# A change to a kernel

A Trainium2 kernel in raw Bass. Each change is traced through the code before it is run; then its result is given, and at the end why.

## The inputs

From the reference program:

~~~python
kernel_name = 'mk_seq_postln_d1_jaxref_r8_17b564'
~~~

The reference program's inputs, by name, type and shape:

~~~text
L0_attn_x: float32 [16, 512, 128]
L0_attn_Wz: float32 [128, 256]
L0_attn_Win: float32 [128, 648]
L0_attn_Wzg: float32 [256, 512]
L0_attn_Wout: float32 [512, 128]
L0_attn_dt_bias: float32 [8]
L0_attn_A_log: float32 [8]
L0_attn_D_param: float32 [8]
L0_ffn_P_w: float32 [64, 128]
L0_ffn_U1: float32 [12, 64]
L0_ffn_U2: float32 [12, 64]
L0_ffn_U3: float32 [12, 64]
L0_ffn_W1: float32 [12, 512, 128]
L0_ffn_W2: float32 [12, 128, 512]
L0_ffn_b2: float32 [12, 128]
~~~

## The kernel

This version passes the check below. Parts that the changes do not touch are left out, as marked.

~~~python
from contextlib import ExitStack
import numpy as np
import concourse.bass as bass
from concourse import mybir
F32 = mybir.dt.float32
F32R = mybir.dt.float32r
I32 = mybir.dt.int32
U32 = mybir.dt.uint32
ALU = mybir.AluOpType
ACT = mybir.ActivationFunctionType
AX = mybir.AxisListType
P = 128
D = 128
NB, T = 16, 512
NC = T // P
H, HD, NS = 8, 64, 64
NQ = H // 2
DI = H * HD
DZ = 2 * D
NK = DZ // P
E, TOPK = 12, 3
HID = 512
NH = HID // P
NG = E * D // T
EG = E // NG
NR = 3
DTROW = 64
DWROW = 32
GROUPS = (2, 2, 2, 2, 2, 2, 2, 2)
GR = len(GROUPS)
FIRST = tuple(sum(GROUPS[:g]) for g in range(GR + 1))
GB = max(GROUPS)
TT = GB * NC
WP = 2 * HID
ROUND = 1.5 * 2.0 ** 23
def tiles_of(g):
    return -(-((TOPK * GROUPS[g] * T + E * (P - 1)) // P) // 4) * 4
TG = max(tiles_of(g) for g in range(GR))
QUADS = [tiles_of(g) // 4 for g in range(GR)]
TILE0 = [sum(tiles_of(k) for k in range(g)) for g in range(GR + 1)]
XGL, HST, HBL, XPS, IDX, DWN, XQ = 2, 2, 2, 2, 3, 6, 2
LOROW = 32
LN_EPS = 1e-5
MIX_USES = (
# ... lines 45 to 57 left out
MIX_USE = {u[0]: n for n, u in enumerate(MIX_USES)}
NX = 3
class Product:
    def __init__(self, sem, name, counts, step=1):
        self.sem, self.name, self.step = sem, name, step
        self.before = [sum(counts[:u]) for u in range(len(counts) + 1)]
        self.done = 0
    def value(self, u, k=None):
        if u < 0:
            return 0
        return (self.before[u + 1] if k is None else self.before[u] + k) * self.step
def layer_program(nc, x, Wz, Win, Wzg, Wout, dt_bias, A_log, D_param, P_w, U1T, U2T, U3T, W1T, W2T, b2, out):
    ctx = ExitStack()
    with ctx:
        at = {}
        def sb(name, shape, dt=F32):
            at[name] = nc.sbuf_base
            return ctx.enter_context(nc.sbuf_tensor(name, shape, dt))
        def over(name, shape, dt, offset):
            return nc.alloc_sbuf_tensor_at(name, shape, dt, offset=offset)
# ... lines 78 to 100 left out
        CT = sb("CT", [P, T])
# ... lines 102 to 118 left out
        Xde = Wt[:, :, :].rearrange("p a b -> p (a b)")[:, 0:(NC - 1) * DI].rearrange("p (c n) -> p c n", c=NC - 1)
        silu_hi = over("silu_hi", [P, NK, T], F32R, at["S"])
        silu_lo = [over("silu_lo0", [P, T], F32R, at["ctd"])[:, :], over("silu_lo1", [P, T], F32R, at["yt"])[:, :]]
        x1g = sb("x1g", [P, GB, NC, D])
        x1T = yt[:, :]
# ... lines 124 to 154 left out
        zeros = arena[:, 6 * T:8 * T]
        xgl = [arena[:, i * T:(i + 1) * T].rearrange("p (j d) -> p j d", j=4) for i in range(XGL)]
        hst = [arena[:, (2 + i) * T:(3 + i) * T] for i in range(HST)]
        hbl = [arena[:, (4 + i) * T:(5 + i) * T] for i in range(HBL)]
# ... lines 159 to 163 left out
        xs = nc.dram_tensor("xs", (TG * P, D), F32, kind="Internal").ap()
        hs = [nc.dram_tensor(f"hs{i}", (TG * P, HID), F32, kind="Internal").ap() for i in range(2)]
        xbs = nc.dram_tensor("xbs", (NB, T, D), F32, kind="Internal").ap()
        xb = [ctx.enter_context(nc.psum_tensor(f"mix_bank{n}", [P, T], F32)) for n in range(NX)]
        turn_bank = ctx.enter_context(nc.psum_tensor("turn_bank", [P, T], F32))
        tp = [turn_bank[:, i * 2 * P:(i + 1) * 2 * P] for i in range(2)]
        hbank = ctx.enter_context(nc.psum_tensor("in_bank", [P, T], F32))
        yb = [ctx.enter_context(nc.psum_tensor(f"out_bank{n}", [P, T], F32)) for n in range(2)]
        rb = ctx.enter_context(nc.psum_tensor("row_bank", [P, T], F32))
        prods = {}
        def product(name, n, step=1):
            prods[name] = Product(ctx.enter_context(nc.semaphore(name)), name, [n] * NB, step)
        def group_product(name, counts, step=1):
            prods[name] = Product(ctx.enter_context(nc.semaphore(name)), name, counts, step)
        for name, n in dict(
# ... lines 179 to 184 left out
            ps_rank=1, rk_v=1, rk=1, run=1, ps_dwT=1, dwT=1, ps_b2=1, xb=1,
            gelu=NC, ps_tg=NC, g_hi=NC, g_lo=NC, ps_y=NC * NG, comb=NC * (E + 1), ln2_v=7, ln2_s=2, o=1,
        ).items():
            product(name, n)
        product("x_in", 1, 16)
        pairs_in = [2 * sum(QUADS)]
        tiles = [tiles_of(g) for g in range(GR)]
        for name, counts in dict(
            run_v=[n - 1 for n in GROUPS], ps_cnt=[1] * GR, pos_v=[12] * GR, pos=[1] * GR, tab_v=[3] * GR, tab=[1] * GR,
            scaled=[n * NC * TOPK for n in GROUPS], ps_tx=pairs_in, x_hi=pairs_in, x_lo=pairs_in, ps_h=tiles, h_out=tiles,
        ).items():
            group_product(name, counts)
        sems = {n: ctx.enter_context(nc.semaphore("set_" + n)) for n in
# ... lines 198 to 201 left out
        def wait(eng, name, b, k=None):
            p = prods[name]
            v = p.value(b, k)
            seen = waited.setdefault(id(eng), {})
            if v <= 0 or seen.get(name, 0) >= v:
                return
            seen[name] = v
            eng.wait_ge(p.sem, v)
        def landed(eng, name, n, size, each=1):
            if n < 0:
                return
            slot = f"{name}{n % size}"
            v = 16 * each * (n // size + 1)
            seen = waited.setdefault(id(eng), {})
            if seen.get(slot, 0) >= v:
                return
            seen[slot] = v
            eng.wait_ge(sems[slot], v)
        def alone(eng):
            eng.nop(nofuse=True)
        def sig(name, ins):
            p = prods[name]
            p.done += 1
            ins.then_inc(p.sem, p.step)
        def link(eng, name, b, ins, count):
            count[0] += 1
            sig(name, ins)
            wait(eng, name, b, count[0])
        def mm3(ps, pairs, start=True, stop=True, before=lambda j: None):
            last = None
            n = len(pairs)
            for j, (s_hi, s_lo, m_hi, m_lo) in enumerate(pairs):
                before(j)
                nc.tensor.matmul(ps, s_hi, m_hi, start=start and j == 0, stop=False)
                nc.tensor.matmul(ps, s_hi, m_lo, start=False, stop=False)
                last = nc.tensor.matmul(ps, s_lo, m_hi, start=False, stop=stop and j == n - 1)
            return last
        def mix_bank(b, use):
            n = MIX_USE[use]
            if n >= NX:
                before, owner = n - NX, b
            else:
                before, owner = max(m for m in range(len(MIX_USES)) if m % NX == n), b - 1
            _, reader, k = MIX_USES[before]
            wait(nc.tensor, reader, owner, k)
            return xb[n % NX]
        def bank_of(use):
            return xb[MIX_USE[use] % NX]
        tok = lambda c: slice(c * P, (c + 1) * P)
        PE, DVE, AC, PO, SP = nc.tensor, nc.vector, nc.scalar, nc.gpsimd, nc.sync
        NW = 2 * E
        CASTS = 9 + NC
        RING = 4
# ... lines 255 to 257 left out
        def w_tile(k):
            if k < E:
                return W1T[:, k, :], w1v[:, k, 0, :], w1v[:, k, 1, :], ring[:, k % RING, :]
            kc, g = divmod(k - E, NG)
            cols = slice(g * T, (g + 1) * T)
            return W2T[kc * P:(kc + 1) * P, cols], w2_hi[:, kc, cols], w2_lo[:, kc, cols], ring[:, k % RING, :]
# ... lines 264 to 354 left out
        def neg_a_ready(eng):
            if eng is AC:
                AC.wait_ge(sems["decay_par"], 48)
                AC.activation(neg_a[:, :], neg_a[:, :], ACT.Exp).then_inc(sems["alog"], 1)
            if eng is DVE:
                DVE.wait_ge(sems["alog"], 1)
                DVE.tensor_scalar(neg_a[:, :], neg_a[:, :], -1.0, None, ALU.mult).then_inc(sems["chain"], 1)
        def router_product(eng):
            if eng is PE:
                PE.wait_ge(sems["small"], 16 * 6)
                PE.wait_ge(sems["pad"], 2)
                PE.matmul(rb[:, 0:NR * E], pw, ut[:, 0:NR * E], start=True, stop=True).then_inc(sems["ps_r"], 1)
            if eng is DVE:
                DVE.wait_ge(sems["ps_r"], 1)
                DVE.tensor_copy(router[:, :], rb[:, 0:NR * E]).then_inc(sems["router"], 1)
        def split_expert_weights(eng, ks):
            for k in ks:
                _, hi, lo, landing = w_tile(k)
                if eng is AC:
                    AC.wait_ge(sems[f"ring{k % RING}"], 16 * (k // RING + 1))
                    AC.copy(hi, landing).then_inc(sems["w_hi"], 1)
                if eng is (PO, DVE)[k % 2]:
                    eng.wait_ge(sems["w_hi"], k + 1)
                    eng.tensor_tensor(lo, landing, hi.bitcast(F32), ALU.subtract).then_inc(sems[f"w_lo{k % 2}"], 1)
        def expert_weights_ready(eng):
            if eng in (PE, DVE, AC, SP, PO):
                eng.wait_ge(sems["w_lo0"], NW // 2)
                eng.wait_ge(sems["w_lo1"], NW // 2)
                eng.wait_ge(sems["w_hi"], NW)
            if eng is PE:
                eng.wait_ge(sems["router"], 1)
# ... lines 386 to 427 left out
                def step(ins):
                    link(PO, "dt_v", b, ins, n)
                    alone(PO)
# ... lines 431 to 466 left out
        def mix_load_next(eng, b):
            if eng is SP:
                wait(SP, "ps_xT", b)
                wait(SP, "x1", b)
                sig("x_in", SP.dma_start(x_in[:, :, :], x_rows(b + 1)))
        def x_rows(b):
            return x[b].rearrange("(c p) d -> p c d", p=P)
# ... lines 474 to 532 left out
        RATES, RATES_LO = slice(0, H), slice(LOROW, LOROW + H)
        CUM, CUM_LO = slice(DTROW, DTROW + H), slice(DTROW + LOROW, DTROW + LOROW + H)
        def inner(rows, sl):
            return rows[sl, :].rearrange("p (c t) -> p c t", c=NC)[:, :, 1:P]
# ... lines 537 to 579 left out
        def mix_scores(eng, b):
# ... lines 581 to 598 left out
            if eng is PO:
                for c in range(NC - 1):
                    wait(PO, "ends", b)
                    wait(PO, "rk", b - 1)
                    wait(PO, "wgt", b - 1)
                    if b and place(b)[1] == 0:
                        wait(PO, "pos", place(b)[0] - 1)
                        wait(PO, "tab", place(b)[0] - 1)
# ... lines 607 to 611 left out
        def mix_states(eng, b):
            N = NQ * HD
            place = (("st01", 0, 1), ("st01", N, 1), ("st2", 0, 2))
            if eng is PE:
                for c, (use, at, _) in enumerate(place):
                    if c != 1:
                        wait(PE, "Xde", b, 2 if c == 0 else 3)
                        ps = mix_bank(b, use)
                    xv = Xde[:, c, :].rearrange("p (q j n) -> p j q n", j=2, n=HD)
                    for j in range(2):
                        last = PE.matmul(ps[j * NS:(j + 1) * NS, at:at + N].rearrange("p (q n) -> p q n", n=HD),
                                         B_tok[:, c, :], xv[:, j], start=True, stop=True)
                    if c > 0:
                        sig("ps_st", last)
            if eng is DVE:
                for c, (use, at, k) in enumerate(place):
                    ps = bank_of(use)[:, at:at + N]
                    wait(DVE, "ps_st", b, k)
                    wait(DVE, "ps_yq", b - 1)
                    wait(DVE, "ps_zg", b)
                    if c == 0:
                        sig("state", DVE.tensor_copy(S[:, 0, :], ps))
                    else:
                        wait(DVE, "state", b, c)
                        sig("st_tmp", DVE.tensor_tensor(
# ... lines 637 to 640 left out
        def mix_decay(eng, b, h):
            q, j = divmod(h, 2)
            W = Wt[:, q % 2, j * T:(j + 1) * T]
            if eng is PE:
# ... lines 645 to 658 left out
        def mix_from_start(eng, b, q):
# ... lines 660 to 665 left out
            if eng is DVE:
                wait(DVE, "ps_decb", b, q + 1)
                wait(DVE, "BC", b)
                wait(DVE, "ps_zg", b)
                wait(DVE, "ps_yq", b if q >= 2 else b - 1, q - 1 if q >= 2 else None)
                sig("ctd", DVE.tensor_tensor(ctd[:, q % 2, :], bank_of(f"decb{q}")[:, 0:cols], CT[:, P:T], ALU.mult))
        def mix_y(eng, b, q):
            if eng is PE:
# ... lines 674 to 677 left out
                for c in range(NC):
                    for j in range(2):
                        h = 2 * q + j
                        at = j * T + c * P
                        PE.matmul(ps[j * HD:(j + 1) * HD, tok(c)], Xd[:, c, h * HD:(h + 1) * HD],
                                  Wt[:, q % 2, at:at + P], start=False, stop=False)
                wait(PE, "state", b)
                wait(PE, "ctd", b, q + 1)
# ... lines 686 to 697 left out
        def mix_out(eng, b):
            if eng is PE:
                wait(PE, "gated", b)
                ps = mix_bank(b, "out")
                for c in range(NC):
                    for q in range(NQ):
                        last = PE.matmul(ps[:, tok(c)], zg[:, q, tok(c)], wout[:, q, :], start=(q == 0), stop=(q == NQ - 1))
                sig("ps_out", last)
            if eng is DVE:
                wait(DVE, "ps_out", b)
                sig("v", DVE.tensor_tensor(x_in[:, :, :], bank_of("out")[:, :].rearrange("p (c d) -> p c d", c=NC),
                                           x_in[:, :, :], ALU.add))
# ... lines 710 to 744 left out
        def place(b):
            g = max(k for k in range(GR) if FIRST[k] <= b)
            return g, b - FIRST[g]
        def route_norm(eng, b):
            if eng is DVE:
                wait(DVE, "v", b)
            norm_stats(eng, b, "ln1", x_in)
            g, s = place(b)
            norm_apply(eng, b, "ln1", x_in, x1g[:, s, :, :], "x1", lambda: wait(DVE, "scaled", g - 1, TOPK * NC * (s + 1)))
# ... lines 754 to 767 left out
        def route_logits(eng, b):
            g, s = place(b)
            if eng is PE:
                wait(PE, "x1T", b)
                for c in range(NC):
                    last = PE.matmul(rb[:, c * P:c * P + NR * E], x1T[:, tok(c)], router[:, :], start=True, stop=True)
                sig("ps_lg", last)
            if eng is AC:
                wait(AC, "ps_lg", b)
                wait(AC, "dwr", b - 1)
                sig("lg", AC.copy(lg[:, :, :].rearrange("p (c r) e -> p c (r e)", c=NC),
                                  rb[:, :].rearrange("p (c n) -> p c n", c=NC)[:, :, 0:NR * E]))
        def route_weights(eng, b):
            g, s = place(b)
            G = NC * NR
# ... lines 783 to 829 left out
        def route_rank(eng, b):
# ... lines 831 to 845 left out
            if eng is DVE:
# ... lines 847 to 855 left out
                if s == 0:
                    wait(DVE, "ps_cnt", g - 1)
                    sig("run", DVE.tensor_reduce(run[:, :], by_expert, AX.X, ALU.add))
                else:
                    sig("run_v", DVE.tensor_reduce(run_new[:, :], by_expert, AX.X, ALU.add))
                    wait(DVE, "run_v", g, s)
                    wait(DVE, "run", b - 1)
                    sig("run", DVE.tensor_tensor(run[:, :], run[:, :], run_new[:, :], ALU.add))
        def route_rows(eng, b):
            if eng is PE:
                wait(PE, "dwr", b)
                wait(PE, "rk", b)
                alone(PE)
                for c in range(NC):
                    last = PE.transpose(rb[0:DWROW, tok(c)], dwpad[:, c, :], ident[:, :])
                sig("ps_dwT", last)
            if eng is AC:
                wait(AC, "ps_dwT", b)
                sig("dwT", AC.copy(dwT[:, :], rb[0:DWROW, :]))
# ... lines 875 to 888 left out
        def positions(eng, g):
            b = FIRST[g + 1] - 1
            nt = GROUPS[g] * NC
            if eng is PE:
# ... lines 893 to 898 left out
                def back(buf, by):
                    return buf[:, 8 - by:8 - by + E]
# ... lines 901 to 918 left out
                                             base[:, :].unsqueeze(1).to_broadcast([P, nt, E]), ALU.mult)
                link(DVE, "pos_v", g, last, n)
                link(DVE, "pos_v", g, DVE.tensor_reduce(pos_s[:, :, 0:nt], pos_e[:, :, 0:nt, :], AX.X, ALU.add), n)
                gathered(DVE, g - IDX)
                sig("pos", DVE.tensor_tensor(idx[:, g % IDX, :, 0:nt], pos_s[:, :, 0:nt], rk[:, :, 0:nt], ALU.add))
                m = [0]
                link(DVE, "tab_v", g, DVE.tensor_tensor(tab_e, iota_e[0:1, :].unsqueeze(2).to_broadcast([1, TG, E]),
                                                        cum_b[0:1, pad].unsqueeze(1).to_broadcast([1, TG, E]), ALU.is_ge), m)
                link(DVE, "tab_v", g, DVE.tensor_reduce(tab_f[:, :], tab_e, AX.X, ALU.add), m)
                link(DVE, "tab_v", g, DVE.tensor_scalar(tab_f[:, :], tab_f[:, :], float(E - 1), None, ALU.min), m)
                wait(DVE, "ps_h", g - 2)
                sig("tab", DVE.tensor_scalar(tab[:, g % 2, :], tab_f[:, :], float(WP), None, ALU.mult))
        def gathered(eng, g):
            if g >= 0:
                for n in range(FIRST[g + 1] * NC - HBL, FIRST[g + 1] * NC):
                    landed(eng, "hbl", n, HBL, TOPK)
        def slot_of(g, k, t):
            return bass.IndirectOffsetOnAxis(ap=idx[:, g % IDX, k, t:t + 1], axis=0)
        CLEARS = -(-TG // 8)
        def clear_slots(eng, n):
            if eng is SP:
                if n == 0:
                    SP.wait_ge(sems["zero_set"], 1)
                r0, r1 = n * 8 * P, min((n + 1) * 8 * P, TG * P)
                SP.dma_start(xs[r0:r1, :].rearrange("(j p) d -> p j d", p=P),
                             zeros[:, 0:r1 - r0].rearrange("p (j d) -> p j d", d=D)).then_inc(sems["zeroed"], 16)
        def zeroed(eng):
            eng.wait_ge(sems["zeroed"], 16 * CLEARS)
        def scale_x(eng, g, t):
            s = FIRST[g] * NC + t
            if eng is AC:
                if t == 0:
                    wait(AC, "x1", FIRST[g + 1] - 1)
                    wait(AC, "wgt", FIRST[g + 1] - 1)
                landed(AC, "xps", s - XPS, XPS, TOPK)
                for k in range(TOPK):
                    sig("scaled", AC.activation(xps[:, s % XPS, k, :], x1g[:, t // NC, t % NC, :], ACT.Copy, scale=wgt[:, k, t:t + 1]))
        def scatter_x(eng, g, t):
            s = FIRST[g] * NC + t
            if eng is PO:
                if t == 0:
                    wait(PO, "pos", g)
                    if g == 0:
                        zeroed(PO)
                    else:
                        for q in range(QUADS[g - 1] - XGL, QUADS[g - 1]):
                            landed(PO, "xgl", sum(QUADS[:g - 1]) + q, XGL)
                wait(PO, "scaled", g, TOPK * (t + 1))
                for k in range(TOPK):
                    PO.indirect_dma_start(out=xs[:, :], out_offset=slot_of(g, k, t), in_=xps[:, s % XPS, k, :],
                                          in_offset=None).then_inc(sems[f"xps{s % XPS}"], 16)
        def load_slots(eng, g, q):
            n = sum(QUADS[:g]) + q
            if eng is SP:
                if q == 0:
                    for s in range(FIRST[g + 1] * NC - XPS, FIRST[g + 1] * NC):
                        landed(SP, "xps", s, XPS, TOPK)
                if n >= XGL:
                    landed(SP, "xgl", n - XGL, XGL)
                    wait(SP, "ps_tx", 0, 2 * (n - XGL + 1))
                SP.dma_start(xgl[n % XGL], xs[q * T:(q + 1) * T, :].rearrange("(j p) d -> p j d", p=P)).then_inc(sems[f"xgl{n % XGL}"], 16)
        def turn_slots(eng, g, p):
            n = 2 * sum(QUADS[:g]) + p
            if eng is PE:
                landed(PE, "xgl", n // 2, XGL)
                wait(PE, "x_lo", 0, n - 1)
                for j in range(2):
                    last = PE.transpose(tp[n % 2][:, tok(j)], xgl[n // 2 % XGL][:, 2 * (n % 2) + j, :], ident[:, :])
                sig("ps_tx", last)
        def split_slots(eng, g, p):
            n = 2 * sum(QUADS[:g]) + p
            hi, lo = xq_hi[:, n % XQ, :], xq_lo[:, n % XQ, :]
            if eng is AC:
                wait(AC, "ps_tx", 0, n + 1)
                if p >= XQ:
                    wait(AC, "ps_h", g, 2 * (p - XQ) + 2)
                else:
                    wait(AC, "ps_h", g - 1, 4 * QUADS[g - 1] + 2 * (p - XQ) + 2 if g else None)
                sig("x_hi", AC.copy(hi, tp[n % 2]))
            if eng is DVE:
                wait(DVE, "x_hi", 0, n + 1)
                sig("x_lo", DVE.tensor_tensor(lo, tp[n % 2], hi.bitcast(F32), ALU.subtract))
        def expert_in(eng, g, j):
            n = 2 * sum(QUADS[:g]) + j // 2
            if eng is PE:
                if j == 0:
                    wait(PE, "tab", g)
                at = PE.value_load(tab[0:1, g % 2, j:j + 1], min_val=0, max_val=(E - 1) * WP)
                wait(PE, "x_lo", 0, n + 1)
                wait(PE, "h_out", g - 1 if j == 0 else g, None if j == 0 else j)
                ps, hi, lo = hbank[:, :], xq_hi[:, n % XQ, tok(j % 2)], xq_lo[:, n % XQ, tok(j % 2)]
                PE.matmul(ps, hi, w1[:, bass.ds(at, HID)], start=True, stop=False)
                PE.matmul(ps, hi, w1[:, bass.ds(at + HID, HID)], start=False, stop=False)
                sig("ps_h", PE.matmul(ps, lo, w1[:, bass.ds(at, HID)], start=False, stop=True))
        def evict_in(eng, g, j):
            v = TILE0[g] + j
            if eng is AC:
                wait(AC, "ps_h", g, j + 1)
                landed(AC, "hst", v - HST, HST)
                sig("h_out", AC.copy(hst[v % HST], hbank[:, :]))
        def store_in(eng, g, j):
            v = TILE0[g] + j
            if eng is SP:
                if j == 0:
                    gathered(SP, g - 2)
                wait(SP, "h_out", g, j + 1)
                SP.dma_start(hs[g % 2][j * P:(j + 1) * P, :], hst[v % HST]).then_inc(sems[f"hst{v % HST}"], 16)
        def gather_h(eng, g, t, k):
            n = FIRST[g] * NC + t
            if eng is PO:
                if t == 0 and k == 0:
                    for v in range(TILE0[g + 1] - HST, TILE0[g + 1]):
                        landed(PO, "hst", v, HST)
                if k == 0:
                    if n >= HBL:
                        wait(PO, "ps_tg", (n - HBL) // NC, (n - HBL) % NC + 1)
                else:
                    PO.wait_ge(sems[f"hbl{n % HBL}"], 16 * (TOPK * (n // HBL) + k))
                PO.indirect_dma_start(out=hbl[n % HBL], out_offset=None, in_=hs[g % 2][:, :], in_offset=slot_of(g, k, t),
                                      compute_op=ALU.add if k else ALU.bypass).then_inc(sems[f"hbl{n % HBL}"], 16)
        def expert_gelu(eng, g, t):
            n = FIRST[g] * NC + t
            if eng is AC:
                landed(AC, "hbl", n, HBL, TOPK)
                sig("gelu", AC.activation(hbl[n % HBL], hbl[n % HBL], ACT.Gelu))
        def combined(eng, n, m):
            if n >= 0:
                wait(eng, "comb", n // NC, n % NC * (E + 1) + (m + 1) * EG)
        def turn_hidden(eng, g, t):
            n = FIRST[g] * NC + t
            if eng is PE:
                wait(PE, "gelu", n // NC, n % NC + 1)
                combined(PE, n - 1, 1)
                for k in range(NH):
                    last = PE.transpose(yb[0][:, tok(k)], hbl[n % HBL][:, tok(k)], ident[:, :])
                sig("ps_tg", last)
        def split_hidden(eng, g, t):
            n = FIRST[g] * NC + t
            b, c = divmod(n, NC)
            if eng is AC:
                wait(AC, "ps_tg", b, c + 1)
                if n:
                    wait(AC, "ps_y", (n - 1) // NC, ((n - 1) % NC + 1) * NG)
                sig("g_hi", AC.copy(gt_hi[:, :], yb[0][:, :]))
            if eng is DVE:
                wait(DVE, "g_hi", b, c + 1)
                sig("g_lo", DVE.tensor_tensor(gt_lo[:, :], yb[0][:, :], gt_hi[:, :].bitcast(F32), ALU.subtract))
        def load_acc(eng, b):
            if eng is SP:
                if b == 0:
                    zeroed(SP)
                landed(SP, "ost", b - 2, 2)
                landed(SP, "xst", b, 1)
                SP.dma_start(acc[b % 2], xbs[b].rearrange("(c p) d -> p c d", p=P)).then_inc(sems[f"accl{b % 2}"], 16)
        def expert_out(eng, g, i):
            t, m = divmod(i, NG)
            n = FIRST[g] * NC + t
            b, c = divmod(n, NC)
            w = slice(m * T, (m + 1) * T)
            if eng is PE:
                wait(PE, "g_lo", b, c + 1)
                if m != 1:
                    combined(PE, *((n - 1, 2) if m == 0 else (n, 0)))
                sig("ps_y", mm3(yb[(m + 1) % 2][:, :], [(gt_hi[:, tok(k)], gt_lo[:, tok(k)], w2_hi[:, k, w], w2_lo[:, k, w])
                                                        for k in range(NH)]))
        def combine(eng, g, i):
            t, m = divmod(i, NG)
            n = FIRST[g] * NC + t
            b, c = divmod(n, NC)
            per = E + 1
            if eng is DVE:
                if c == 0 and m == 0:
                    landed(DVE, "accl", b, 2)
                wait(DVE, "ps_y", b, c * NG + m + 1)
                for s in range(EG):
                    e = m * EG + s
                    k = c * per + e
                    ps, wt, dst = yb[(m + 1) % 2][:, s * D:(s + 1) * D], dw2[:, b % DWN, c, e:e + 1], (acc[b % 2][:, c, :], acc_odd[:, :])[e % 2]
                    if e >= 2:
                        wait(DVE, "comb", b, k - 1)
                    if e == 1:
                        sig("comb", DVE.tensor_scalar(dst, ps, wt, None, ALU.mult))
                    else:
                        sig("comb", DVE.scalar_tensor_tensor(dst, ps, wt, dst, ALU.mult, ALU.add))
                if m == NG - 1:
                    wait(DVE, "comb", b, (c + 1) * per - 1)
                    sig("comb", DVE.tensor_tensor(acc[b % 2][:, c, :], acc[b % 2][:, c, :], acc_odd[:, :], ALU.add))
                    wait(DVE, "comb", b, (c + 1) * per)
                    if c == NC - 1:
                        norm_stats(DVE, b, "ln2", acc[b % 2])
        def finish_root(eng, b):
            if eng is AC:
                norm_stats(AC, b, "ln2", acc[b % 2])
        def finish(eng, b):
            norm_apply(eng, b, "ln2", acc[b % 2], acc[b % 2], "o", lambda: None)
            if eng is SP:
                wait(SP, "o", b)
                SP.dma_start(out[b].rearrange("(c p) d -> p c d", p=P), acc[b % 2]).then_inc(sems[f"ost{b % 2}"], 16)
        HOOKS = 21
        XS, LS = 10, 13
        DS, YS = 9, 18
        def due(at, span, n):
            return range(max(0, n * at // span), max(0, min(n, n * (at + 1) // span))) if at < span else range(0)
        def share(eng, b, i):
            now = b * HOOKS + i
            for g in range(GR):
                at, span, nt = now - FIRST[g + 1] * HOOKS, HOOKS * GROUPS[g], GROUPS[g] * NC
                d2, dy = at - span - DS + 5, at - span - YS
                jobs = nt * NG
                if at < 0 or dy > span + 8:
                    continue
                lin, tiles_in = at - LS, 4 * QUADS[g]
                if lin == -2:
                    for q in range(XGL):
                        load_slots(eng, g, q)
                if lin == -1:
                    turn_slots(eng, g, 0)
                if lin == 0:
                    split_slots(eng, g, 0)
                if 1 <= lin - 1 <= tiles_in:
                    evict_in(eng, g, lin - 2)
                if 0 <= lin - 1 < tiles_in:
                    expert_in(eng, g, lin - 1)
                    p, r = divmod(lin - 1, 2)
                    if p + 1 < 2 * QUADS[g]:
                        if r == 0:
                            turn_slots(eng, g, p + 1)
                        else:
                            split_slots(eng, g, p + 1)
                            if p % 2 == 0 and p // 2 + XGL < QUADS[g]:
                                load_slots(eng, g, p // 2 + XGL)
                if 2 <= lin - 1 <= tiles_in + 1:
                    store_in(eng, g, lin - 3)
                for k in reversed(range(TOPK)):
                    for t in due(d2 - k, span, nt):
                        if t % NC == 0 and k == 0:
                            load_acc(eng, FIRST[g] + t // NC)
                        gather_h(eng, g, t, k)
                for t in due(d2 - 4, span, nt):
                    expert_gelu(eng, g, t)
                for j in due(dy - 4, span, jobs):
                    if j % (NC * NG) == NC * NG - 1:
                        finish(eng, FIRST[g] + j // (NC * NG))
                for j in due(dy - 2, span, jobs):
                    if j % (NC * NG) == NC * NG - 1:
                        finish_root(eng, FIRST[g] + j // (NC * NG))
                if dy == -1 and g == 0:
                    turn_hidden(eng, 0, 0)
                if dy == 0 and g == 0:
                    split_hidden(eng, 0, 0)
                for j in due(dy - 1, span, jobs):
                    combine(eng, g, j)
                    if j % NG == NG - 1:
                        if j < jobs - 1:
                            split_hidden(eng, g, j // NG + 1)
                        elif g + 1 < GR:
                            split_hidden(eng, g + 1, 0)
                for j in due(dy, span, jobs):
                    expert_out(eng, g, j)
                    if j % NG == NG - 1:
                        if j < jobs - 1:
                            turn_hidden(eng, g, j // NG + 1)
                        elif g + 1 < GR:
                            turn_hidden(eng, g + 1, 0)
                for t in due(at - 1, XS, nt):
                    scatter_x(eng, g, t)
                for t in due(at, XS, nt):
                    scale_x(eng, g, t)
            if HOOKS <= now < HOOKS + CLEARS:
                clear_slots(eng, now - HOOKS)
        TAIL = 2 * HOOKS * GROUPS[-1] + YS + 8
        def body(eng, b):
            more = b + 1 < NB
            mix_silu_split(eng, b)
            mix_X(eng, b, range(1, NC))
            share(eng, b, 0)
            mix_rates(eng, b)
            mix_zg(eng, b)
            share(eng, b, 1)
            mix_scores(eng, b)
            share(eng, b, 2)
            mix_states(eng, b)
            mix_decay(eng, b, 0)
            share(eng, b, 3)
            for q in range(NQ):
                mix_from_start(eng, b, q)
                mix_decay(eng, b, 2 * q + 1)
                share(eng, b, 4 + 2 * q)
                if q < NQ - 1:
                    mix_decay(eng, b, 2 * q + 2)
                mix_y(eng, b, q)
                share(eng, b, 5 + 2 * q)
            mix_out(eng, b)
            share(eng, b, 12)
            route_norm(eng, b)
            share(eng, b, 13)
            if more:
                mix_load_next(eng, b)
            route_transpose(eng, b)
            share(eng, b, 14)
            route_logits(eng, b)
            if more:
                mix_x(eng, b + 1)
            share(eng, b, 15)
            route_weights(eng, b)
            if more:
                mix_dt(eng, b + 1)
                mix_bc(eng, b + 1)
            share(eng, b, 16)
            route_rank(eng, b)
            share(eng, b, 17)
            if more:
                mix_z(eng, b + 1)
            route_rows(eng, b)
            share(eng, b, 18)
            route_b2(eng, b)
            share(eng, b, 19)
            if more:
                mix_X(eng, b + 1, [0])
            if place(b)[1] == GROUPS[place(b)[0]] - 1:
                positions(eng, place(b)[0])
            share(eng, b, 20)
        def first_body(eng, b):
            mix_x(eng, b)
            neg_a_ready(eng)
            if eng is PE:
                PE.wait_ge(sems["wbdt"], 2)
            mix_dt(eng, b)
            if eng is PE:
                PE.wait_ge(sems["cast"], 7 + NC)
            mix_bc(eng, b)
            mix_z(eng, b)
            mix_silu_split(eng, b)
            mix_X(eng, b, range(NC))
            router_product(eng)
            mix_rates(eng, b)
            mix_zg(eng, b)
            mix_scores(eng, b)
            split_expert_weights(eng, range(0, 4))
            mix_states(eng, b)
            mix_decay(eng, b, 0)
            k = 4
            for q in range(NQ):
                mix_from_start(eng, b, q)
                mix_decay(eng, b, 2 * q + 1)
                split_expert_weights(eng, range(k, k + 2))
                if q < NQ - 1:
                    mix_decay(eng, b, 2 * q + 2)
                mix_y(eng, b, q)
                split_expert_weights(eng, range(k + 2, k + 4))
                k += 4
            split_expert_weights(eng, range(k, NW))
            mix_out(eng, b)
            expert_weights_ready(eng)
            route_norm(eng, b)
            mix_load_next(eng, b)
            route_transpose(eng, b)
            route_logits(eng, b)
            mix_x(eng, b + 1)
            route_weights(eng, b)
            mix_dt(eng, b + 1)
            mix_bc(eng, b + 1)
            route_rank(eng, b)
            mix_z(eng, b + 1)
            route_rows(eng, b)
            route_b2(eng, b)
            mix_X(eng, b + 1, [0])
        def program(eng):
            waited[id(eng)] = {}
            setup(eng)
            first_body(eng, 0)
            for b in range(1, NB):
                body(eng, b)
            for now in range(NB * HOOKS, NB * HOOKS + TAIL):
                share(eng, now // HOOKS, now % HOOKS)
            if eng is SP:
                for b in range(NB - 2, NB):
                    landed(SP, "ost", b, 2)
        block = ctx.enter_context(nc.Block())
        @block.sync
        def _(eng):
            program(SP)
        @block.tensor
        def _(eng):
            program(PE)
        @block.vector
        def _(eng):
            program(DVE)
        @block.scalar
        def _(eng):
            program(AC)
        @block.gpsimd
        def _(eng):
            program(PO)
        for p in prods.values():
            assert p.done == p.before[-1] - (p.name == "x_in"), (p.name, p.done, p.before[-1])
def kernel(L0_attn_x, L0_attn_Wz, L0_attn_Win, L0_attn_Wzg, L0_attn_Wout, L0_attn_dt_bias, L0_attn_A_log,
           L0_attn_D_param, L0_ffn_P_w, L0_ffn_U1, L0_ffn_U2, L0_ffn_U3, L0_ffn_W1, L0_ffn_W2, L0_ffn_b2):
    import concourse.bacc as bacc
    from concourse.bass_utils import run_bass_kernel_spmd
    lay = np.ascontiguousarray
    w2 = np.asarray(L0_ffn_W2)
    arrays = dict(
        x=lay(L0_attn_x), Wz=lay(L0_attn_Wz), Win=lay(L0_attn_Win), Wzg=lay(L0_attn_Wzg), Wout=lay(L0_attn_Wout),
        dt_bias=lay(L0_attn_dt_bias), A_log=lay(L0_attn_A_log), D_param=lay(L0_attn_D_param), P_w=lay(L0_ffn_P_w),
        U1T=lay(np.asarray(L0_ffn_U1).T), U2T=lay(np.asarray(L0_ffn_U2).T), U3T=lay(np.asarray(L0_ffn_U3).T),
        W1T=lay(np.asarray(L0_ffn_W1).transpose(2, 0, 1)),
        W2T=lay(w2.transpose(2, 0, 1).reshape(w2.shape[2], -1)),
        b2=lay(L0_ffn_b2),
    )
    nc = bacc.Bacc("TRN2", target_bir_lowering=False, num_devices=1)
    aps = [nc.dram_tensor("in_" + k, v.shape, mybir.dt.from_np(v.dtype), kind="ExternalInput").ap() for k, v in arrays.items()]
    res = nc.dram_tensor("result", (NB, T, D), F32, kind="ExternalOutput").ap()
    layer_program(nc, *aps, res)
    r = run_bass_kernel_spmd(nc, [{"in_" + k: v for k, v in arrays.items()}], core_ids=[0])
    return r.results[0]["result"]
~~~

## The check

Each version is built for the chip and then run in the instruction-level simulator with its race detector on. The run must end, and the outputs must be finite and agree with the reference within bounds. A version can fail by a data race, a semaphore race, a deadlock, NaN or inf, wrong values, a read of memory that it has not written, or a refusal by the build. The simulator fills memory that was never written with NaN and refuses most reads of bytes that still belong to an earlier tile.

## Change 1, to the kernel above

~~~diff
--- before.py
+++ after.py
@@ -1116,39 +1116,35 @@
                 SP.dma_start(out[b].rearrange("(c p) d -> p c d", p=P), acc[b % 2]).then_inc(sems[f"ost{b % 2}"], 16)
         HOOKS = 21
         XS, LS = 10, 13
-        DS, YS = 9, 18
+        YS, AHEAD = 18, 12
         def due(at, span, n):
             return range(max(0, n * at // span), max(0, min(n, n * (at + 1) // span))) if at < span else range(0)
         def share(eng, b, i):
             now = b * HOOKS + i
             for g in range(GR):
                 at, span, nt = now - FIRST[g + 1] * HOOKS, HOOKS * GROUPS[g], GROUPS[g] * NC
-                d2, dy = at - span - DS + 5, at - span - YS
+                dy = at - span - YS
+                d2 = dy + AHEAD
                 jobs = nt * NG
                 if at < 0 or dy > span + 8:
                     continue
-                lin, tiles_in = at - LS, 4 * QUADS[g]
-                if lin == -2:
+                j, tiles_in = at - LS, 4 * QUADS[g]
+                if j == -2:
                     for q in range(XGL):
                         load_slots(eng, g, q)
-                if lin == -1:
+                if j == -1:
                     turn_slots(eng, g, 0)
-                if lin == 0:
                     split_slots(eng, g, 0)
-                if 1 <= lin - 1 <= tiles_in:
-                    evict_in(eng, g, lin - 2)
-                if 0 <= lin - 1 < tiles_in:
-                    expert_in(eng, g, lin - 1)
-                    p, r = divmod(lin - 1, 2)
-                    if p + 1 < 2 * QUADS[g]:
-                        if r == 0:
-                            turn_slots(eng, g, p + 1)
-                        else:
-                            split_slots(eng, g, p + 1)
-                            if p % 2 == 0 and p // 2 + XGL < QUADS[g]:
-                                load_slots(eng, g, p // 2 + XGL)
-                if 2 <= lin - 1 <= tiles_in + 1:
-                    store_in(eng, g, lin - 3)
+                if 0 <= j < tiles_in:
+                    expert_in(eng, g, j)
+                    evict_in(eng, g, j)
+                    p, r = divmod(j, 2)
+                    if r == 0 and p + 1 < 2 * QUADS[g]:
+                        turn_slots(eng, g, p + 1)
+                        split_slots(eng, g, p + 1)
+                        if p % 2 == 0 and p // 2 + XGL < QUADS[g]:
+                            load_slots(eng, g, p // 2 + XGL)
+                    store_in(eng, g, j)
                 for k in reversed(range(TOPK)):
                     for t in due(d2 - k, span, nt):
                         if t % NC == 0 and k == 0:
@@ -1156,30 +1152,22 @@
                         gather_h(eng, g, t, k)
                 for t in due(d2 - 4, span, nt):
                     expert_gelu(eng, g, t)
-                for j in due(dy - 4, span, jobs):
-                    if j % (NC * NG) == NC * NG - 1:
-                        finish(eng, FIRST[g] + j // (NC * NG))
-                for j in due(dy - 2, span, jobs):
-                    if j % (NC * NG) == NC * NG - 1:
-                        finish_root(eng, FIRST[g] + j // (NC * NG))
+                for i in due(dy - 4, span, jobs):
+                    if i % (NC * NG) == NC * NG - 1:
+                        finish(eng, FIRST[g] + i // (NC * NG))
+                for i in due(dy - 2, span, jobs):
+                    if i % (NC * NG) == NC * NG - 1:
+                        finish_root(eng, FIRST[g] + i // (NC * NG))
                 if dy == -1 and g == 0:
                     turn_hidden(eng, 0, 0)
-                if dy == 0 and g == 0:
                     split_hidden(eng, 0, 0)
-                for j in due(dy - 1, span, jobs):
-                    combine(eng, g, j)
-                    if j % NG == NG - 1:
-                        if j < jobs - 1:
-                            split_hidden(eng, g, j // NG + 1)
-                        elif g + 1 < GR:
-                            split_hidden(eng, g + 1, 0)
-                for j in due(dy, span, jobs):
-                    expert_out(eng, g, j)
-                    if j % NG == NG - 1:
-                        if j < jobs - 1:
-                            turn_hidden(eng, g, j // NG + 1)
-                        elif g + 1 < GR:
-                            turn_hidden(eng, g + 1, 0)
+                for i in due(dy, span, jobs):
+                    expert_out(eng, g, i)
+                    combine(eng, g, i)
+                    if i % NG == NG - 1 and (i < jobs - 1 or g + 1 < GR):
+                        after = (g, i // NG + 1) if i < jobs - 1 else (g + 1, 0)
+                        turn_hidden(eng, *after)
+                        split_hidden(eng, *after)
                 for t in due(at - 1, XS, nt):
                     scatter_x(eng, g, t)
                 for t in due(at, XS, nt):
~~~

### Trace

1. The diff, in order.
   - `DS` goes and `AHEAD = 12` arrives. `d2` changes from `at - span - 4` to `dy + 12 = at - span - 6`, which moves `gather_h`, `load_acc` and `expert_gelu` two hooks later.
   - `lin` becomes `j`. `split_slots(0)` joins `turn_slots(0)` at `j == -1`. `evict_in`, `split_slots(p+1)`, `load_slots` and `store_in` move into the hook of `expert_in(j)` (turn_bank, xq, xgl, in_bank, hst, hs).
   - The finish loops only rename `j` to `i`.
   - `split_hidden(0,0)` moves from `dy == 0` to `dy == -1`. `combine` moves from `dy - 1` to `dy`, after its `expert_out`, followed by turn and split of the next hidden tile (out_bank0/1, gt_hi, gt_lo, acc).

2. Constants. Each group has span 42, nt = 8, NG = 12·128/512 = 3 and jobs = 24. `tiles_of` gives (3072+1524)//128 = 35, rounded up to 36, so QUADS = 9. Token tile t comes due at T = 5, 10, 15, 20, 26, 31, 36, 41. Job 3t+2 comes due at the same T(t).

3. No function body changes, so every wait inside a function stays. What can break is a wait for something emitted later in the common order, or a pair of accesses whose protection rests on the order of the calls, such as a wait in another function emitted earlier on the same engine.

4. First trip of the in-projection. At j=-2, quads 0 and 1 load. At j=-1, `turn_slots(0)` signals ps_tx, AC waits `ps_tx` n+1 and writes xq_hi, and DVE waits `x_hi` and writes xq_lo. At j=0, `expert_in(0)` waits `x_lo` 1, which is already emitted. `evict_in(0)` waits `ps_h` 1 and `store_in(0)` waits `h_out` 1, each emitted immediately before. All are backward waits.

5. Does an early split overwrite xq that PE still reads? `split_slots(p+1)` is emitted at j=2p and waits `ps_h` 2(p+1-2)+2 = 2p, which covers tiles 0..2p-1. Tile 2p-1 is the last user of pair p-1, the owner of that slot. At p=0 of a later group the wait is 36-4+2 = 34 in g-1, covering pair 16; pair 17 sits in the other slot. Pair 1 waits 36, covering pair 17. Closed.

6. Both `tp` halves lie in one bank, and the Trainium skill's PSUM page says two engines on one bank × quadrant collide even at different columns. Can PE transpose pair p+1 while AC or DVE reads pair p? On PE, `turn_slots(p+1)` follows `expert_in(2p)`, which did `wait(PE, "x_lo", 0, n + 1)` for pair p. That count arrives after DVE's read, which itself waited for AC's. At a group change, the previous group's tile 34 made the same wait for pair 17. The AC and DVE reads of one pair are ordered by `x_hi`. The bank has one user at a time.

7. `load_slots` at j=4m loads quad m+2 and waits `ps_tx` 2(m+1), meaning pairs 2m and 2m+1 are turned. Pair 2m+1 was turned two lines above. The last load is quad 8 at j=24, at=37. The next group's first scatter is at at=43 and waits for the xgl landings. Closed by `landed(PO, "xgl", ...)`.

8. in_bank and hst, middle trip j=17: PE waits `h_out` 17, AC waits `ps_h` 18 and the landing of store 15, and SP waits `h_out` 18. Store 15 was emitted two hooks before. The last trip, j=35, is at at=48. SP's load at the same hook precedes its store, but that load needs only turn p+1, which needs nothing from store j. No cycle.

9. Does the later gather break anything? k=0 of t is at dy=T(t)-12, k=1 at -11, k=2 at -10, and gelu at -8. The first gather of a group is at at=53, after the last store at 48, and waits the hst landings. hbl slot reuse waits `ps_tg` of n-2. `turn_hidden(t-2)` is at T(t-3); for t=3 that is 5 against a gather at 8. For t=4 it is 10 against 14. Across groups, t=0 gathers at the old group's dy=35 and needs turn 6, emitted at 31; t=1 gathers at 40 and needs turn 7, emitted at 36. t=2 gathers at 3 and needs the new turn 0 at -1. All backward.

10. Gelu before turn: for t=0, gelu is at dy=-3 and the turn at -1; for t=3, 12 against 15. The three gathers stay chained by `PO.wait_ge(sems[f"hbl..."])`, and gelu waits 48 per use.

11. Later gathers against hs and idx reuse. Gathers of group g end at at=42+6+43=91. The store of g+2 starts at 84+13=97 and waits `gathered`. `positions(g+3)` falls at 125 and waits `gathered(DVE, g - IDX)`. Both are backward.

12. `load_acc`: block s=0 loads at dy=-7 and s=1 at dy=14, waiting ost of b-2. Those finishes come at relative dy -18 and 3. Closed by `landed(SP, "ost", b - 2, 2)`. The accumulator's bytes therefore have no pending store when reloaded.

13. Out-projection. m=0 and m=2 use yb[1], m=1 and the turn use yb[0]. At i=2: `expert_out` waits comb of m=0, `combine` waits ps_y 3, the turn of n+1 waits comb of m=1, and split waits `ps_tg` and ps_y of all three. DVE's `combine(m=2)` and the turn use different banks. At i=3, PE waits g_lo, so AC and DVE have finished with yb[0] before m=1 writes it; m=0 also waits comb 12 of the prior tile. gt_hi and gt_lo are overwritten only after `ps_y` of n-1 and then `g_hi`. Closed.

14. Group ends: i=23 at dy=41 turns and splits (g+1, 0) once; the `g == 0` branch supplies the first. For g=7 the condition suppresses both. Thus ps_tg, g_hi and g_lo each occur once per tile, matching NC per block, and the closing assert holds. Evict and store run 36 times, split 18 times. `TAIL` = 110 reaches dy=49; the last finish is at 45.

15. LN2: `combine` with DVE stats is at dy=20 or 41, root at 22 or 43, finish at 24 or 45. DVE stats still precede root and finish. The `norm_stats` lines are left out. In body hooks these are 17, 19 and 0, so `route_norm` after hook 12 does not fall between them. dw2 of b is last read at b+5 hook 17, one hook earlier than before.

16. Name reuse: `j` is no longer rebound by the later loops, which use `i`. `after` is unpacked to (g, t), matching both signatures. `DS` has no other printed use.

17. Forecast: every moved wait points backward and each reused buffer keeps its guard. The riskiest access is PE's transpose into the shared turn_bank beside the earlier split, closed by `wait(PE, "x_lo", 0, n + 1)` in `expert_in`. A pass is expected; the left-out norm lines carry the remaining doubt.

Verdict before the run: it passes the check (chance of passing: 92 in 100).

### Result

The version passed the check.

## Why change 1 passed

A near version deadlocked:

~~~text
DeadlockException: Deadlock detected!
simulate(): machine quiescent with 19 timeline(s) still parked — deadlock:
  Core 0: ACT waits for PE, PE waits for ACT.
  Core 0: ACT is stuck at I-21551 (TensorCopy, kernel.py:1062): ps_tg (Sem166) is 0 and must be >= 1. PE I-3382 (Mat
~~~

From that version to this one:

~~~diff
--- before.py
+++ after.py
@@ -1117,5 +1117,5 @@
         HOOKS = 21
         XS, LS = 10, 13
-        YS, AHEAD = 18, 8
+        YS, AHEAD = 18, 12
         def due(at, span, n):
             return range(max(0, n * at // span), max(0, min(n, n * (at + 1) // span))) if at < span else range(0)
~~~

Each engine runs its own queue in order, so ACT must issue the gelu of a hidden tile before the split that waits for that tile's transpose. This rule comes from the code.

`turn_hidden` waits for `gelu`. `split_hidden`, now in the same hook, makes ACT wait for `ps_tg`. Token tile t comes due at T(t) = 5, 10, 15, 20, 26, 31, 36, 41, so its gelu falls at dy = T(t) + 4 - AHEAD.

With AHEAD = 12, `d2 = dy + AHEAD` puts gelu 0 at dy = -3, ahead of turn and split 0 at -1. Gelu 1 falls at 2 against 5, gelu 4 at 18 against 20. The next group's gelu 0 falls at 39 against 41.

With AHEAD = 8, gelu 0 falls at dy = 1. ACT reaches `split_hidden(eng, 0, 0)` at dy = -1 and parks there. PE's first turn waits for a gelu queued behind that copy.

The message agrees: ACT is stuck at I-21551, a TensorCopy, because `ps_tg` is 0 and must be at least 1, and the two engines wait on each other. PE's own wait is cut off in the message; it is likely the `gelu` wait. The two versions differ only in AHEAD.

The trace in hindsight. The forecast was right. Step 10 decided it: gelu 0 at dy = -3 before the turn at -1, and 12 against 15 for t=3. Step 9 closed the other side of the lead, the reuse of hbl.

Step 7 is false in "the next group's first scatter is at at=43". `due(at - 1, XS, nt)` is empty for argument 0 and first yields tile 0 at argument 1, so that scatter is at at=44. The order it supports still holds.

Step 17 named the turn_bank access as riskiest; the near run broke at the gelu lead instead. Step 15 rested partly on the left-out `norm_stats` lines, and the pass settles that doubt for the simulator. No chip run is shown.

To carry over. When a software pipeline moves a consumer into its producer's hook, recompute for the first tile and for the widest gap that each engine issues the earlier stage before any wait depending on it. Here that is ACT's gelu before the split that waits for PE's transpose.
